# Gram matrix accumulation in the whitening prologue: tile width, image pairing and evacuation from PSUM

A Trainium2 kernel in raw Bass, reviewed for correctness before it was run.

## The reference

~~~python
import numpy as np
import jax
import jax.numpy as jnp
def _softmax(x, axis=-1):
    return jax.nn.softmax(x, axis=axis)
def _gelu(x):
    return jax.nn.gelu(x, approximate=True)
def _silu(x):
    return jax.nn.silu(x)
def _sigmoid(x):
    return jax.nn.sigmoid(x)
def _layernorm(x, axis=-1, eps=1e-05):
    m = jnp.mean(x, axis=axis, keepdims=True)
    v = jnp.var(x, axis=axis, keepdims=True)
    return (x - m) / jnp.sqrt(v + eps)
def _scatter_add(tgt, idx, src, axis=0):
    return tgt.at[idx].add(src)
def _segment_sum(src, seg, n):
    return jax.ops.segment_sum(src, seg, n)
kernel_name = 'mk_conv_attn_hybrid_d2_conv_nhwc256_r4_900e4d'
def setup_inputs(seed: int=0):
    np.random.seed(seed)
    _w = jnp.asarray
    def _rec_inputs():
        import jax
        import jax.numpy as jnp
        _gk = jax.random.key(seed)
        x = -8.268e-05 + 0.9999 * jax.random.normal(jax.random.fold_in(_gk, 1), (16, 56, 56, 64), jnp.float32)
        return x
    x = _rec_inputs()
    def _L0_conv_setup():
        import jax, jax.numpy as jnp
        import numpy as np
        EPS = 1e-05
        M_PER_GROUP = 16
        ITER_NUM = 5
        def _iter_norm_whiten(x, gamma, beta):
            B, H, W, C = x.shape
            g = C // M_PER_GROUP
            m = M_PER_GROUP
            N = B * H * W
            xt = jnp.transpose(x, (3, 0, 1, 2)).reshape(C, N)
            mu = jnp.mean(xt, axis=1, keepdims=True)
            f = xt - mu
            fg = f.reshape(g, m, N)
            cov = jnp.einsum('gmn,gkn->gmk', fg, fg) / (jnp.float32(N) - 1.0)
            eye = jnp.eye(m, dtype=x.dtype)
            cov = (1.0 - EPS) * cov + EPS * eye
            trace = jnp.trace(cov, axis1=1, axis2=2)[:, None, None]
            sigma = cov / trace
            P = jnp.broadcast_to(eye, (g, m, m))
            for _ in range(ITER_NUM):
                P = (3.0 * P - P @ P @ P @ sigma) / 2.0
            wm = P / jnp.sqrt(trace)
            f_hat = jnp.einsum('gmk,gkn->gmn', wm, fg).reshape(C, B, H, W)
            out = jnp.transpose(f_hat, (1, 2, 3, 0))
            return gamma * out + beta
        key = jax.random.key(seed)
        k1, = jax.random.split(key, 1)
        x = jax.random.normal(k1, (16, 56, 56, 64), dtype=jnp.float32)
        gamma = jnp.ones((1, 1, 1, 64), dtype=jnp.float32)
        beta = jnp.zeros((1, 1, 1, 64), dtype=jnp.float32)
        return {'x': x, 'gamma': gamma, 'beta': beta}
    _L0_conv_all = _L0_conv_setup()
    _L0_conv_in = {k: v for k, v in _L0_conv_all.items() if k in ('gamma', 'beta')}
    del _L0_conv_all
    def _L1_attn_setup():
        import jax, jax.numpy as jnp
        import numpy as np
        WINDOW = 16
        EPS = 1e-05
        key = jax.random.key(seed)
        k1, = jax.random.split(key, 1)
        x = jax.random.normal(k1, (2, 4096, 64), dtype=jnp.float32)
        gamma = jnp.ones((64,), dtype=jnp.float32)
        beta = jnp.zeros((64,), dtype=jnp.float32)
        return {'x': x, 'gamma': gamma, 'beta': beta}
    _L1_attn_all = _L1_attn_setup()
    _L1_attn_in = {k: v for k, v in _L1_attn_all.items() if k in ('gamma', 'beta')}
    del _L1_attn_all
    def _L1_ffn_setup():
        import jax, jax.numpy as jnp
        import numpy as np
        NUM_EXPERTS = 8
        TOP_K = 2
        B, S, D = (8, 2048, 64)
        def _moe(tokens, router_w, w1, b1, w2, b2):
            N = tokens.shape[0]
            E = router_w.shape[0]
            logits = tokens.astype(jnp.float32) @ router_w.astype(jnp.float32).T
            probs = jax.nn.softmax(logits, axis=-1)
            rw, re = jax.lax.top_k(probs, TOP_K)
            if TOP_K > 1:
                rw = rw / jnp.maximum(rw.sum(-1, keepdims=True), 1e-12)
            rw = rw.astype(tokens.dtype)
            combine = jnp.zeros((N, E), tokens.dtype).at[jnp.arange(N)[:, None], re].set(rw)
            out = tokens
            for e in range(E):
                h = jax.nn.gelu(tokens @ w1[e] + b1[e], approximate=False)
                y = h @ w2[e] + b2[e]
                out = out + combine[:, e:e + 1] * y
            return out
        key = jax.random.key(seed)
        ks = jax.random.split(key, 4)
        scale = 1.0 / np.sqrt(D).astype(np.float32)
        return {'input_embeddings': jax.random.normal(ks[0], (B, S, D), jnp.float32), 'router_w': jax.random.normal(ks[1], (NUM_EXPERTS, D), jnp.float32) * scale, 'w1': jax.random.normal(ks[2], (NUM_EXPERTS, D, D), jnp.float32) * scale, 'b1': jnp.zeros((NUM_EXPERTS, D), jnp.float32), 'w2': jax.random.normal(ks[3], (NUM_EXPERTS, D, D), jnp.float32) * scale, 'b2': jnp.zeros((NUM_EXPERTS, D), jnp.float32)}
    _L1_ffn_all = _L1_ffn_setup()
    _L1_ffn_in = {k: v for k, v in _L1_ffn_all.items() if k in ('router_w', 'w1', 'b1', 'w2', 'b2')}
    del _L1_ffn_all
    return {'x': x, 'L0_conv_gamma': _L0_conv_in['gamma'], 'L0_conv_beta': _L0_conv_in['beta'], 'L1_attn_gamma': _L1_attn_in['gamma'], 'L1_attn_beta': _L1_attn_in['beta'], 'L1_ffn_router_w': _L1_ffn_in['router_w'], 'L1_ffn_w1': _L1_ffn_in['w1'], 'L1_ffn_b1': _L1_ffn_in['b1'], 'L1_ffn_w2': _L1_ffn_in['w2'], 'L1_ffn_b2': _L1_ffn_in['b2']}
def reference(x, L0_conv_gamma, L0_conv_beta, L1_attn_gamma, L1_attn_beta, L1_ffn_router_w, L1_ffn_w1, L1_ffn_b1, L1_ffn_w2, L1_ffn_b2):
    import jax
    import jax.numpy as jnp
    def _L0_conv_ref(x, gamma, beta):
        import jax, jax.numpy as jnp
        import numpy as np
        EPS = 1e-05
        M_PER_GROUP = 16
        ITER_NUM = 5
        def _iter_norm_whiten(x, gamma, beta):
            B, H, W, C = x.shape
            g = C // M_PER_GROUP
            m = M_PER_GROUP
            N = B * H * W
            xt = jnp.transpose(x, (3, 0, 1, 2)).reshape(C, N)
            mu = jnp.mean(xt, axis=1, keepdims=True)
            f = xt - mu
            fg = f.reshape(g, m, N)
            cov = jnp.einsum('gmn,gkn->gmk', fg, fg) / (jnp.float32(N) - 1.0)
            eye = jnp.eye(m, dtype=x.dtype)
            cov = (1.0 - EPS) * cov + EPS * eye
            trace = jnp.trace(cov, axis1=1, axis2=2)[:, None, None]
            sigma = cov / trace
            P = jnp.broadcast_to(eye, (g, m, m))
            for _ in range(ITER_NUM):
                P = (3.0 * P - P @ P @ P @ sigma) / 2.0
            wm = P / jnp.sqrt(trace)
            f_hat = jnp.einsum('gmk,gkn->gmn', wm, fg).reshape(C, B, H, W)
            out = jnp.transpose(f_hat, (1, 2, 3, 0))
            return gamma * out + beta
        return _iter_norm_whiten(x, gamma, beta)
    def _L1_attn_ref(x, gamma, beta):
        import jax, jax.numpy as jnp
        import numpy as np
        WINDOW = 16
        EPS = 1e-05
        B, N, D = x.shape
        w = WINDOW
        W = 2 * w + 1
        scale = D ** (-0.5)
        kv_pad = jnp.pad(x, ((0, 0), (w, w), (0, 0)))
        idx = jnp.arange(N)[:, None] + jnp.arange(W)[None, :]
        windows = kv_pad[:, idx]
        scores = jnp.einsum('bnd,bnwd->bnw', x, windows) * scale
        attn = jax.nn.softmax(scores, axis=-1)
        out = jnp.einsum('bnw,bnwd->bnd', attn, windows)
        mu = jnp.mean(out, axis=-1, keepdims=True)
        var = jnp.var(out, axis=-1, keepdims=True)
        out = (out - mu) * jax.lax.rsqrt(var + EPS) * gamma + beta
        return out
    def _L1_ffn_ref(input_embeddings, router_w, w1, b1, w2, b2):
        import jax, jax.numpy as jnp
        import numpy as np
        NUM_EXPERTS = 8
        TOP_K = 2
        B, S, D = (8, 2048, 64)
        def _moe(tokens, router_w, w1, b1, w2, b2):
            N = tokens.shape[0]
            E = router_w.shape[0]
            logits = tokens.astype(jnp.float32) @ router_w.astype(jnp.float32).T
            probs = jax.nn.softmax(logits, axis=-1)
            rw, re = jax.lax.top_k(probs, TOP_K)
            if TOP_K > 1:
                rw = rw / jnp.maximum(rw.sum(-1, keepdims=True), 1e-12)
            rw = rw.astype(tokens.dtype)
            combine = jnp.zeros((N, E), tokens.dtype).at[jnp.arange(N)[:, None], re].set(rw)
            out = tokens
            for e in range(E):
                h = jax.nn.gelu(tokens @ w1[e] + b1[e], approximate=False)
                y = h @ w2[e] + b2[e]
                out = out + combine[:, e:e + 1] * y
            return out
        b, s, d = input_embeddings.shape
        tokens = input_embeddings.reshape(b * s, d)
        return _moe(tokens, router_w, w1, b1, w2, b2).reshape(b, s, d)
    def _gn(v, G=32, eps=1e-05):
        B_, H_, W_, C_ = v.shape
        g = v.reshape(B_, H_, W_, G, C_ // G)
        m = jnp.mean(g, axis=(1, 2, 4), keepdims=True)
        s = jnp.var(g, axis=(1, 2, 4), keepdims=True)
        return ((g - m) / jnp.sqrt(s + eps)).reshape(v.shape)
    def _ln_c(v, eps=1e-06):
        m = jnp.mean(v, axis=-1, keepdims=True)
        s = jnp.var(v, axis=-1, keepdims=True)
        return (v - m) / jnp.sqrt(s + eps)
    def _ln_t(v, eps=1e-05):
        m = jnp.mean(v, axis=-1, keepdims=True)
        s = jnp.var(v, axis=-1, keepdims=True)
        return (v - m) / jnp.sqrt(s + eps)
    def _to_tokens(v):
        B_, H_, W_, C_ = v.shape
        return v.reshape(B_, H_ * W_, C_)
    def _from_tokens(t, like):
        return t.reshape(like.shape)
    x = _L0_conv_ref(x, L0_conv_gamma, L0_conv_beta)
    t = _to_tokens(x)
    t = t + _L1_attn_ref(_ln_t(t), L1_attn_gamma, L1_attn_beta)
    t = t + _L1_ffn_ref(_ln_t(t), L1_ffn_router_w, L1_ffn_w1, L1_ffn_b1, L1_ffn_w2, L1_ffn_b2)
    x = _from_tokens(t, x)
    return x
_drawn_inputs = setup_inputs
def setup_inputs(seed=0):
    import zlib
    import numpy as np
    out = dict(_drawn_inputs(seed))
    spreads = {'L0_conv_gamma': (1.0, 0.2),
     'L0_conv_beta': (0.0, 0.1),
     'L1_attn_gamma': (1.0, 0.2),
     'L1_attn_beta': (0.0, 0.1),
     'L1_ffn_b1': (0.0, 0.505),
     'L1_ffn_b2': (0.0, 0.322)}
    factors = {}
    for name, (base, spread) in spreads.items():
        noise = np.random.default_rng([zlib.crc32(name.encode()), seed]).standard_normal(out[name].shape)
        drawn = base * np.exp(spread * noise) if base else spread * noise
        out[name] = jnp.asarray(drawn.astype(out[name].dtype))
    for name, factor in factors.items():
        out[name] = (out[name] * factor).astype(out[name].dtype)
    return out
~~~

## The kernel before

This version passed the check below.

Parts that the change does not touch are left out, as marked.

~~~python
import concourse.bass as bass
from concourse import mybir
from contextlib import ExitStack
H = 2
BLK = 64
NB = 7
CH = NB * BLK
C = 64
WIN = 16
KEYS = BLK + 2 * WIN
E = 8
PARTS = 3
CP = 32
M_GROUP = 16
ITERS = 5
EPS_W = 1e-5
EPS_LN = 1e-5
SLOT2 = [0, 1, 0, 1, 0, 1, 2]
SLOT3 = [0, 1, 2, 0, 1, 2, 3]
NX = 4
ROUTE_GEXP = 3
def hybrid_kernel(nc, x, g0, b0, g1, b1v, rw, w1, b1, w2, b2, k_eye, k_fold, k_group, k_block, k_band,
                  k_rank, k_sel, out):
    f32, bf16, f32r = mybir.dt.float32, mybir.dt.bfloat16, mybir.dt.float32r
    ALU, ACT, AX = mybir.AluOpType, mybir.ActivationFunctionType, mybir.AxisListType
    IMGS, HH, WW, _ = x.shape
    NP = IMGS // H
    TOK = HH * WW
    CPI = TOK // CH
    G = NP * CPI
    N = IMGS * TOK
    PTOK = H * TOK // 128
    assert CPI == 7 and G % 2 == 0 and NP >= NX and PTOK * 128 == H * TOK
    SCALE = float(C) ** -0.5
    x_flat = x.rearrange("i a b c -> (i a b c)")
    x_pairs = x_flat.rearrange("(n p f) -> n p f", n=NP, p=128)
    x_chunks = x_flat.rearrange("(h g b p c) -> h g p b c", h=H, g=G, b=NB, p=BLK)
    out_chunks = out.rearrange("i a b c -> (i a b c)").rearrange("(h g b p c) -> h g p b c", h=H, g=G, b=NB, p=BLK)
    spill = nc.dram_tensor("tn_spill", (G, 128, CH), f32).ap()
    ctx = ExitStack()
    with ctx:
        def sb(name, shape, dt=f32):
            return ctx.enter_context(nc.sbuf_tensor(name, shape, dt))
        def pb(name, shape):
            return ctx.enter_context(nc.psum_tensor(name, shape, f32))
        def sem(name):
            return ctx.enter_context(nc.semaphore(name))
# ... lines 48 to 66 left out
        ARENA = 9016
        arena = sb("arena", [128, ARENA])
        logits = sb("logits", [128, NB * CPI, E])
        def carve(at, shape, dt=f32, rows=128, base=arena, size=ARENA):
# ... lines 71 to 83 left out
            return view
        x1 = carve([0], [NX, PTOK * C], base=resid, size=G * CH)
        at = [4 * CH]
        colsum = carve(at, [NP, C])
        colsum2 = carve(at, [2, C])
        gram = carve(at, [C])
        srow = carve(at, [C])
        scol = carve(at, [1])
# ... lines 92 to 123 left out
        with nc.sbuf_tensor("yb", [128, 7, CH], f32) as yb:
# ... lines 125 to 139 left out
        p2 = pb("p2", [128, 512])
        p34 = pb("p34", [128, 2, 512])
        p56 = pb("p56", [128, 2, 512])
        p7 = pb("p7", [128, 512])
        s_const, s_weights, s_x1 = sem("consts_in"), sem("weights_in"), [sem(f"x1_in{i}") for i in range(NX)]
        s_zero, s_prep, s_prep_pool = sem("zeroed"), sem("prep_done"), sem("prep_pool")
        s_gram, s_colsum = sem("gram_done"), sem("colsum_done")
        s_cd, s_cp, s_ca = sem("chain_dve"), sem("chain_pe"), sem("chain_act")
        s_x2 = [sem(f"x2_in{i}") for i in range(7)]
# ... lines 149 to 168 left out
        def walk(eng, step, period, chunks, skew, after=lambda c: None):
            assert chunks % period == 0 and skew <= period
            for c in range(period):
                step(c, c, lambda d, c=c: d <= c)
# ... lines 173 to 184 left out
        def route_image(g, c):
            im = g // 7 - (1 if c == 6 else 2)
            return im if 0 <= im < NP - 1 and c != 5 else None
        blk = ctx.enter_context(nc.Block())
        @blk.sync
        def _(sp):
            for n in range(NX):
                sp.dma_start(x1[:, n, :], x_pairs[n]).then_inc(s_x1[n], 16)
            for dst, src in ((eye[:, :], k_eye), (fold, k_fold), (group, k_group),
                             (block, k_block), (band[:, :], k_band),
# ... lines 195 to 199 left out
                sp.dma_start(dst, src).then_inc(s_const, 16)
            for n in range(NX, NP):
                sp.wait_ge(s_gram, n + 1 - NX)
                sp.wait_ge(s_colsum, n + 1 - NX)
                sp.dma_start(x1[:, n % NX, :], x_pairs[n]).then_inc(s_x1[n % NX], 16)
            def step(g, c, has):
                if has(0):
# ... lines 207 to 227 left out
            for k in range(3):
                spilled = sum(1 for c in range(7) if SLOT2[c] == k) * NP
                sp.wait_ge(s_sp[k], 16 * spilled)
            sp.wait_ge(s_s, G)
# ... lines 232 to 322 left out
        def _(act):
# ... lines 324 to 332 left out
            def step(g, c, has):
# ... lines 334 to 350 left out
                if has(1):
                    q, cq = g - 1, prv(c, 1)
                    wait(act, s_xnt, q + 1)
                    wait(act, s_s, q - 1)
                    if isinstance(q, int) and q == 0:
                        act.wait_ge(s_zero, 2)
                    if cq < 6:
# ... lines 358 to 361 left out
                    for h in range(H):
                        r = slice(64 * h, 64 * h + 64)
                        last = a.activation(qry[r, SLOT2[cq], :, 64 * h:64 * h + 64], p2[r, 0:CH].rearrange("p (b q) -> p b q", b=NB), ACT.Copy)
                    last.then_inc(s_xnts, 1)
                if has(3):
                    q = g - 3
# ... lines 368 to 371 left out
                if has(2):
# ... lines 373 to 375 left out
                    for k, (lo, n) in enumerate(((0, 4), (4, 3))):
                        last = a.activation(v_s[:, lo:lo + n, :, 0:C],
                                            p56[0:KEYS, k, 0:n * 128].rearrange("p (b h c) -> p b h c", b=n, h=H),
                                            ACT.Copy)
                    last.then_inc(s_vs, 1)
                if has(5):
                    q, sl = g - 5, SLOT2[prv(c, 5)]
# ... lines 383 to 394 left out
                im = image_routed(g, c)
                if c == ROUTE_GEXP and im is not None:
                    wait(act, s_gap, im + 1)
                    a.activation(top[:, 3, :], top[:, 2, :], ACT.Exp).then_inc(s_gexp, 1)
# ... lines 399 to 404 left out
                if has(2):
                    q = g - 2
                    wait(act, s_s, q + 1)
                    a.activation(prob[:, :, :].rearrange("p b q -> p (b q)"),
                                 p34[0:KEYS].rearrange("p a n -> p (a n)")[:, 0:NB * H * BLK], ACT.Exp, scale=SCALE).then_inc(s_p, 1)
            cur = {}
            def spill_count(q, cq, per, uses):
                return cur["i"](cq) * per + uses
            def image_routed(g, c):
                return route_image(g, c) if isinstance(g, int) else cur["period"] - (1 if c == 6 else 2)
            for g in range(14):
                step(g, g % 7, lambda d, g=g: d <= g)
            with act.Fori(2, G // 7) as i:
                for c in range(7):
                    cur["i"] = lambda cq, c=c: i if cq <= c else i - 1
                    cur["period"] = i
                    step(i * 7 + c, c, lambda d: True)
            def gelu(g, c, j):
                u = g * 4 + j
                wait(act, s_h, u + 1)
                wait(act, s_gm, u - 1)
                a.activation(hid[:, j % 2, :].rearrange("p (h n) -> p h n", h=H),
                             (p34 if j % 2 == 0 else p56)[:, :, 0:CH], ACT.Gelu, bias=b1_s[:, j:j + 1]).then_inc(s_g, 1)
            def double(g, c):
                wait(act, s_cts, g + 1)
                wait(act, s_l2, 4 * (g - 1))
                a.activation(ct_s[H * CP:, c, :], ct_s[0:H * CP, c, :], ACT.Copy).then_inc(s_ctd, 1)
            def high(g, c):
                if isinstance(g, int) and g >= G:
                    return
                n = cur["round"](g)
                wait(act, s_td[c], 32 * n)
                wait(act, s_h, 4 * (g - 1))
                a.activation(thl[:, c], tdup[:, c].rearrange("p (h n) -> p h n", h=H), ACT.Copy).then_inc(s_hi, 1)
            def step3(g, c, has, i, first=0):
                if has(0):
                    for j in range(first, 2):
                        gelu(g, c, j)
                if has(1):
                    wait(act, s_l2, 4 * g)
                    wait(act, s_tt, g - 1)
                    a.activation(y3, p2[:, 0:CH], ACT.Copy).then_inc(s_y3s, 1)
                if has(0):
                    if not (isinstance(g, int) and g + 1 >= G):
                        cur["round"] = lambda _: (i + 1 if c == 0 else i + 2)
                        high(g + 1, 1 - c)
                    gelu(g, c, 2)
                    gelu(g, c, 3)
                    if not (isinstance(g, int) and g + 1 >= G):
                        double(g + 1, 1 - c)
            cur["round"] = lambda _: 1
            for c in range(7):
                step(G + c, c, lambda d, c=c: d > c)
                if c == 3:
                    act.wait_ge(s_t2, G)
                    high(0, 0)
                    a.preload_act_table_set("gelu_and_others")
                if c == 4:
                    act.wait_ge(s_zero, 3)
                    double(0, 0)
                if c == 5:
                    gelu(0, 0, 0)
            step3(0, 0, lambda d: d <= 0, 0, first=1)
            step3(1, 1, lambda d: d <= 1, 0)
            step3(2, 0, lambda d: True, 1)
            act.wait_ge(s_gap, NP)
            a.activation(top[:, 3, :], top[:, 2, :], ACT.Exp).then_inc(s_gexp, 1)
            step3(3, 1, lambda d: True, 1)
            with act.Fori(2, G // 2 - 1) as i:
                step3(i * 2, 0, lambda d: True, i)
                step3(i * 2 + 1, 1, lambda d: True, i)
            step3(G - 2, 0, lambda d: True, G // 2 - 1)
            step3(G - 1, 1, lambda d: True, G // 2 - 1)
            step3(G, 0, lambda d: d > 0, G // 2)
        @blk.vector
        def _(dve):
            v = nc.vector
            n_cd = [0]
            def link(ins):
                n_cd[0] += 1
                ins.then_inc(s_cd, 1)
                dve.wait_ge(s_cd, n_cd[0])
            for n in range(NP):
                dve.wait_ge(s_x1[n % NX], 16 * (n // NX + 1))
                v.tensor_reduce(colsum[:, n, :], x1[:, n % NX, :].rearrange("p (t c) -> p c t", c=C), AX.X, ALU.add).then_inc(s_colsum, 1)
            dve.wait_ge(s_colsum, NP)
            for k in range(2):
                last = v.tensor_reduce(colsum2[:, k, :], colsum.rearrange("p n c -> p c n"), AX.X, ALU.add)
            link(last)
            dve.wait_ge(s_gram, NP)
            link(v.tensor_copy(gram, p34[:, 0, 0:C]))
            dve.wait_ge(s_cp, 1)
            v.tensor_copy(scol, p2[:, C:C + 1])
            link(v.tensor_copy(srow, p2[:, 0:C]))
            v.tensor_scalar(neg_mean[:, :], scol, -1.0 / N, None, ALU.mult)
            link(v.tensor_scalar(outer, srow, scol, -1.0 / N, ALU.mult, ALU.mult))
            link(v.tensor_tensor(outer, outer, p2[:, 2 * C:3 * C], ALU.add))
            link(v.tensor_tensor(outer, outer, block, ALU.mult))
            link(v.scalar_tensor_tensor(covd[0:64], eye[0:64, 0:64], EPS_W, outer[0:64], ALU.mult, ALU.add))
            link(v.tensor_tensor(p15[0:64], covd[0:64], eye[0:64, 0:64], ALU.mult))
            link(v.tensor_reduce(small1[0:64, 1:2], p15[0:64], AX.X, ALU.add))
            dve.wait_ge(s_cp, 2)
            link(v.tensor_copy(small1[0:64, 0:1], p7[0:64, 0:1]))
            link(v.reciprocal(small1[0:64, 2:3], small1[0:64, 0:1]))
            link(v.tensor_scalar(psig[0:64, 1, :], covd[0:64], small1[0:64, 2:3], None, ALU.mult))
            link(v.tensor_scalar(p15[0:64], eye[0:64, 0:64], 1.5, None, ALU.mult))
            link(v.scalar_tensor_tensor(psig[0:64, 0, :], psig[0:64, 1, :], -0.5, p15[0:64], ALU.mult, ALU.add))
            for it in range(ITERS - 1):
                dve.wait_ge(s_cp, 3 + 2 * it)
                v.tensor_scalar(p15[0:64], psig[0:64, 0, :], 1.5, None, ALU.mult)
                link(v.tensor_copy(pq[0:64].rearrange("p a b -> p (a b)"), p2[0:64, 0:2 * C]))
                dve.wait_ge(s_cp, 4 + 2 * it)
                link(v.scalar_tensor_tensor(psig[0:64, 0, :], p7[0:64, 0:C], -0.5, p15[0:64], ALU.mult, ALU.add))
            dve.wait_ge(s_ca, 3)
            link(v.tensor_tensor(small1[0:64, 5:6], small1[0:64, 0:1], small1[0:64, 4:5], ALU.mult))
            link(v.scalar_tensor_tensor(small1[0:64, 6:7], small1[0:64, 5:6], -0.5, small1[0:64, 4:5], ALU.mult, ALU.mult))
            link(v.scalar_tensor_tensor(small1[0:64, 7:8], small1[0:64, 6:7], 1.5, small1[0:64, 4:5], ALU.add, ALU.mult))
            link(v.tensor_scalar(rmat[0:64], psig[0:64, 0, :], small1[0:64, 7:8], None, ALU.mult))
            link(v.tensor_tensor(rmat[0:64], rmat[0:64], gam0, ALU.mult))
            v.tensor_tensor(w1_lo[:, :], w1_f, w1_hi[:, :].bitcast(f32), ALU.subtract)
            dve.wait_ge(s_cp, 3 + 2 * (ITERS - 1))
            dve.wait_ge(s_zero, 1)
            v.tensor_copy(white[0:64, 0, :], p2[0:64, 0:C])
            dve.wait_ge(s_prep_pool, 4 * PARTS - 1)
            v.tensor_copy(white[64:128, 1, :], p2[64:128, 0:C]).then_inc(s_prep, 1)
            T = NB * CPI
            def route(im, k):
                if k == 12:
                    wait(dve, s_gexp, im + 1)
                else:
                    wait(dve, s_top, im * 17 + (k + 1 if k < 12 else k))
                val = pick[:, 2]
                r = 0 if k < 6 else 1
                def over_e(x):
                    return x.unsqueeze(2).to_broadcast([128, T, E])
                if k in (0, 6):
                    ins = v.tensor_reduce(top[:, r, :], val, AX.X, ALU.max)
                if k in (1, 7):
                    ins = v.tensor_tensor(pick[:, r], val, over_e(top[:, r, :]), ALU.is_equal)
                if k in (2, 8):
                    ins = v.tensor_tensor(pick[:, r], pick[:, r], rank[:, :].unsqueeze(1).to_broadcast([128, T, E]), ALU.mult)
                if k in (3, 9):
                    ins = v.tensor_reduce(top[:, 4, :], pick[:, r], AX.X, ALU.max)
                if k in (4, 10):
                    ins = v.tensor_tensor(pick[:, r], pick[:, r], over_e(top[:, 4, :]), ALU.is_equal)
                if k == 5:
                    ins = v.scalar_tensor_tensor(val, pick[:, 0], -1e30, val, ALU.mult, ALU.add)
                if k == 11:
                    v.tensor_tensor(top[:, 2, :], top[:, 1, :], top[:, 0, :], ALU.subtract).then_inc(s_gap, 1)
                    return
                if k == 12:
                    ins = v.tensor_scalar(top[:, 0, :], top[:, 3, :], 1.0, None, ALU.add)
                if k == 13:
                    ins = v.reciprocal(top[:, 1, :], top[:, 0, :])
                if k == 14:
                    ins = v.tensor_tensor(top[:, 2, :], top[:, 3, :], top[:, 1, :], ALU.mult)
                if k == 15:
                    ins = v.tensor_tensor(pick[:, 0], pick[:, 0], over_e(top[:, 1, :]), ALU.mult)
                if k == 16:
                    ins = v.tensor_tensor(pick[:, 1], pick[:, 1], over_e(top[:, 2, :]), ALU.mult)
                if k == 17:
                    v.tensor_tensor(comb[:, bass.ds(im * (T * E), T * E)].rearrange("p (t e) -> p t e", e=E),
                                    pick[:, 0], pick[:, 1], ALU.add).then_inc(s_comb, 1)
                    return
                ins.then_inc(s_top, 1)
            def per_block(x):
                return x.unsqueeze(2).to_broadcast([128, NB, C])
            def step(g, c, has):
                lo, hi = norms(has)
                ybc = yb[:, c].rearrange("p (b c) -> p b c", b=NB)
                sl3, sl4 = SLOT2[prv(c, 3)], SLOT2[prv(c, 4)]
                ab = slice(0 if has(0) else 1, 2 if has(4) else 1)
                two = slice(0 if has(0) else 2, 3 if has(4) else 1, 2)
                if has(0):
                    wait(dve, s_ys, g + 1)
                    for b in range(NB):
                        last = v.bn_stats(st[:, 0, b, :], ybc[:, b, :])
                if has(4):
                    wait(dve, s_t2, g - 3)
                    for b in range(NB):
                        last = v.bn_stats(st[:, 1, b, :], t_s[:, sl4, b, :])
                if lo < hi:
                    last.then_inc(s_v, 1)
                    wait(dve, s_v, g * 4 + 1)
                    v.tensor_tensor(sm[:, 0, two, :], st[:, ab, :, 1], st[:, ab, :, 4], ALU.add)
                    v.tensor_tensor(sm[:, 1, two, :], st[:, ab, :, 1], st[:, ab, :, 4], ALU.subtract)
                    v.tensor_tensor(sm[:, 2, two, :], st[:, ab, :, 2], st[:, ab, :, 5], ALU.add).then_inc(s_v, 1)
                if has(3):
                    wait(dve, s_sq, g - 2)
                    v.tensor_reduce(sm[:, 0, 1, :], sq[:, :, 0:C], AX.X, ALU.add)
                    v.tensor_scalar(sm[:, 1, 1, :], sq[:, :, C], EPS_LN, None, ALU.mult)
                if lo < hi:
                    wait(dve, s_v, g * 4 + 2)
                    v.tensor_scalar(sm[:, 3, two, :], sm[:, 0, two, :], 0.5, None, ALU.mult)
                    v.tensor_tensor(sm[:, 4, two, :], sm[:, 1, two, :], sm[:, 1, two, :], ALU.mult).then_inc(s_v, 1)
                    wait(dve, s_v, g * 4 + 3)
                    v.scalar_tensor_tensor(sm[:, 4, two, :], sm[:, 4, two, :], C / 4.0, sm[:, 2, two, :], ALU.mult, ALU.add).then_inc(s_v, 1)
                if has(3):
                    v.scalar_tensor_tensor(sm[:, 5, 1, :], sm[:, 0, 1, :], 1.0 / C, sm[:, 1, 1, :], ALU.mult, ALU.add)
                if lo < hi:
                    wait(dve, s_v, g * 4 + 4)
                    v.tensor_scalar(sm[:, 5, two, :], sm[:, 4, two, :], 1.0 / C, EPS_LN, ALU.mult, ALU.add).then_inc(s_w, 1)
                im = route_image(g, c) if isinstance(g, int) else cur["period"] - (1 if c == 6 else 2)
                routed = None if im is None or c == 5 else 3 * ((c + 1) % 7)
# ... lines 609 to 636 left out
                if has(4):
                    wait(dve, s_tc, g - 3)
                    v.tensor_tensor(tn_s[:, sl4], tn_s[:, sl4], per_block(sm[:, 9, 2, :]), ALU.mult).then_inc(s_tn, 1)
                if has(6) and prv(c, 6) == 6:
                    wait(dve, s_ls, g - 5)
                    v.tensor_copy(pick[:, 2], logits[:, :, :]).then_inc(s_top, 1)
# ... lines 643 to 650 left out
                wait(dve, s_ct, g + 1)
                v.tensor_copy(ct_s[0:H * CP, c, :], p7[0:H * CP, 0:CH]).then_inc(s_cts, 1)
            def low(g, c):
                wait(dve, s_hi, g + 1)
                v.tensor_tensor(thl[64:128, c], tdup[64:128, c].rearrange("p (h n) -> p h n", h=H),
                                thl[64:128, c].bitcast(f32), ALU.subtract).then_inc(s_lo, 1)
            def parts_step(g, c, k):
                src = comb[:, bass.ds(g * (NB * E), NB * E)].rearrange("p (b e) -> p b e", b=NB)
                parts = cparts[:, c].rearrange("p (b k e) -> p k b e", b=NB, k=CP // E)
                if k == 0:
                    wait(dve, s_ct, g - 1)
                    v.tensor_scalar(parts[:, 0], src, 1.0, None, ALU.mult).then_inc(s_cs, 1)
                else:
                    wait(dve, s_cs, g * 4 + k)
                if k == 1:
                    v.tensor_tensor(cr, src, parts[:, 0], ALU.subtract).then_inc(s_cs, 1)
                if k == 2:
                    v.tensor_copy(parts[:, 1], cr).then_inc(s_cs, 1)
                if k == 3:
                    v.tensor_tensor(cf, cr, parts[:, 1], ALU.subtract).then_inc(s_cs, 1)
                if k == 4:
                    v.tensor_copy(parts[:, 2], cf).then_inc(s_cpt, 1)
            def gate(g, c, j):
                u = g * 4 + j
                wait(dve, s_g, u + 1)
                wait(dve, s_c, u + 1)
                wait(dve, s_l2, u - 1)
                v.tensor_tensor(gated[:, j % 2, :].rearrange("p (h n) -> p h n", h=H),
                                hid[:, j % 2, :].rearrange("p (h n) -> p h n", h=H),
                                p01[:, :, 0:CH], ALU.mult).then_inc(s_gm, 1)
            def step3(g, c, has, more=True, routing=((), (), (), ())):
                if has(0):
                    for j in range(4):
                        if more and j < 2:
                            parts_step(g + 1, 1 - c, 2 * j)
                            parts_step(g + 1, 1 - c, 2 * j + 1)
                        if j == 2:
                            if more:
                                parts_step(g + 1, 1 - c, 4)
                                low(g + 1, 1 - c)
                            if has(1):
                                finish(g - 1, 1 - c)
                        if j == 3 and more:
                            ct_copy(g + 1, 1 - c)
                        gate(g, c, j)
                        for k in routing[j]:
                            route(NP - 1, k)
                elif has(1):
                    finish(g - 1, 1 - c)
            def finish(q, cq):
                wait(dve, s_tt, q + 1)
                stored(dve, q, cq)
                v.tensor_tensor(fin[:, cq, :], p7[:, 0:CH], resid[:, bass.ds(q * CH, CH)], ALU.add).then_inc(s_fin, 1)
            def stored(eng, q, cq):
                if isinstance(q, int):
                    wait(eng, s_out[cq], 32 * (q // 2))
                else:
                    wait(eng, s_out[cq], 32 * cur["fin"])
            for c in range(7):
                if c == 4:
                    ct_copy(0, 0)
                step(G + c, c, lambda d, c=c: d > c)
                if c == 3:
                    dve.wait_ge(s_zero, 3)
                    dve.wait_ge(s_comb, NP - 2)
                    for k in range(5):
                        parts_step(0, 0, k)
                    low(0, 0)
            dve.wait_ge(s_comb, NP - 1)
            dve.wait_ge(s_res, G)
            for g in range(4):
                routing = [(4 * g + j,) for j in range(4)] if g < 3 else [(12, 13), (14, 15), (16,), (17,)]
                step3(g, g % 2, lambda d, g=g: d <= g, routing=routing)
            dve.wait_ge(s_comb, NP)
            with dve.Fori(2, G // 2 - 1) as i:
                cur["fin"] = i - 1
                step3(i * 2, 0, lambda d: True)
                cur["fin"] = i
                step3(i * 2 + 1, 1, lambda d: True)
            step3(G - 2, 0, lambda d: True)
            step3(G - 1, 1, lambda d: True, more=False)
            step3(G, 0, lambda d: d > 0, more=False)
        @blk.tensor
        def _(pe):
            t = nc.tensor
            for n in range(NP):
                pe.wait_ge(s_x1[n % NX], 16 * (n // NX + 1))
                for k in range(PTOK):
                    hh = (n * PTOK + k) % 2
                    tile = x1[:, n % NX, k * C:(k + 1) * C]
                    last = t.matmul(p34[64 * hh:64 * hh + 64, 0, 0:C], tile, tile,
                                    start=(n * PTOK + k < 2), stop=(n * PTOK + k >= NP * PTOK - 2))
                last.then_inc(s_gram, 1)
            pe.wait_ge(s_const, 16 * 11)
            pe.wait_ge(s_zero, 1)
            pe.wait_ge(s_cd, 2)
            t.matmul(p2[:, 0:C], ones, colsum2[:, 0, :], start=True, stop=True)
            t.matmul(p2[:, C:C + 1], colsum2.rearrange("p a b -> p (a b)"), ones[:, 0:1], start=True, stop=True)
            t.matmul(p2[:, 2 * C:3 * C], fold, gram, start=True, stop=True).then_inc(s_cp, 1)
            pe.wait_ge(s_cd, 9)
            t.matmul(p7[0:64, 0:1], group, small1[0:64, 1:2], start=True, stop=True).then_inc(s_cp, 1)
            for it in range(ITERS - 1):
                pe.wait_ge(s_cd, 14 + 2 * it)
                t.matmul(p2[0:64, 0:2 * C], psig[0:64, 0, :], psig[0:64].rearrange("p a b -> p (a b)"),
                         start=True, stop=True).then_inc(s_cp, 1)
                pe.wait_ge(s_cd, 15 + 2 * it)
                t.matmul(p7[0:64, 0:C], pq[0:64, 0, :], pq[0:64, 1, :], start=True, stop=True).then_inc(s_cp, 1)
            pe.wait_ge(s_cd, 14 + 2 * (ITERS - 1) + 5)
            t.matmul(p2[:, 0:C], fold[0:64, :], rmat[0:64], start=True, stop=True).then_inc(s_cp, 1)
            def flip(dst, src, weights, width=BLK, blocks=range(NB)):
                for b in blocks:
                    for h in range(H):
                        last = t.matmul(dst[64 * h:64 * h + 64, b * width:(b + 1) * width], src[:, b * BLK:(b + 1) * BLK],
                                        weights[:, h * width:(h + 1) * width], start=True, stop=True)
                return last
            def to_paired(dst, src):
                for b in range(NB // 2):
                    t.transpose(dst[:, b * 128:(b + 1) * 128], src[:, b * 128:(b + 1) * 128], eye[:, :])
                return flip(dst, src, eye, blocks=[NB - 1])
            def from_paired(dst, src, weights, width, bias=None):
                def product(region, stationary, moving, m):
                    if bias is not None:
                        t.matmul(region, ones_h[:, 0:m], bias[:, 0:m], start=True, stop=False)
                    return t.matmul(region, stationary, moving, start=bias is None, stop=True)
                for b in range(NB // 2):
                    product(dst[:, b * 2 * width:(b + 1) * 2 * width], src[:, b * 128:(b + 1) * 128], weights, 128)
                for h in range(H):
                    last = product(dst[64 * h:64 * h + 64, (NB - 1) * width:NB * width], src[:, (NB - 1) * BLK:CH],
                                   weights[:, h * width:(h + 1) * width], 64)
                return last
            def step(g, c, has):
                if has(0):
                    pe.wait_ge(s_x2[c], 32 * (g // 7 + 1) if isinstance(g, int) else 32 * (cur["i"] + 1))
                    wait(pe, s_tnts, g - 5)
                    to_paired(p01[:, 0], x2[:, SLOT3[c], :]).then_inc(s_xt, 1)
                if has(6):
                    q, sl = g - 6, SLOT2[prv(c, 6)]
                    wait(pe, s_tnts, q + 1)
                    wait(pe, s_xnts, min(g - 1, G) if isinstance(g, int) else g - 1)
                    wait(pe, s_ls, q)
                    from_paired(p2[:, CH:], tnt_s[:, sl, :], router[:, :, :].rearrange("p h e -> p (h e)"), E).then_inc(s_l, 1)
                if has(0):
                    if isinstance(g, int) and g == 0:
                        pe.wait_ge(s_prep, 1)
                    wait(pe, s_ys, g)
                    wait(pe, s_xts, g + 1)
                    from_paired(p01[:, 1], xt_s[:, :], white[:, :, :].rearrange("p h c -> p (h c)"), C,
                                bias=bet0_rows).then_inc(s_y, 1)
                if has(1):
                    q = g - 1
                    wait(pe, s_xn, q + 1)
                    wait(pe, s_xnts, q)
                    wait(pe, s_ls, g - 5)
                    flip(p2, xn_s[:, :, :].rearrange("p b c -> p (b c)"), eye).then_inc(s_xnt, 1)
                if has(3):
                    q = g - 3
                    wait(pe, s_pm, q + 1)
                    wait(pe, s_vs, q + 1)
                    wait(pe, s_t, q)
                    for b in range(NB):
                        for h in range(H):
                            last = t.matmul(p7[64 * h:64 * h + 64, b * (C + 1):(b + 1) * (C + 1)],
                                            prob[:, b, 64 * h:64 * h + 64], v_s[:, b, h, :], start=True, stop=True)
                    last.then_inc(s_o, 1)
                if has(2):
                    q, cq = g - 2, prv(c, 2)
                    wait(pe, s_kts, q + 2 if has(1) else q + 1)
                    wait(pe, s_vs, q)
                    for b in range(NB):
                        last = t.transpose(p56[0:KEYS, b // 4, (b % 4) * 128:(b % 4 + 1) * 128],
                                           keys_t[:, cq, b * BLK:b * BLK + KEYS], eye[:, :])
                    last.then_inc(s_vt, 1)
                if has(5):
                    q, sl = g - 5, SLOT2[prv(c, 5)]
                    wait(pe, s_tn, q + 1)
                    if has(0):
                        wait(pe, s_xts, g + 1)
                    else:
                        wait(pe, s_tnts, q)
                    to_paired(p01[:, 0], tn_s[:, sl].rearrange("p b c -> p (b c)")).then_inc(s_tnt, 1)
                if has(2):
# ... lines 832 to 834 left out
                    for b in range(NB):
                        last = t.matmul(p34[0:KEYS, b // 4, (b % 4) * 128:(b % 4 + 1) * 128],
                                        keys_t[:, cq, b * BLK:b * BLK + KEYS], qry[:, SLOT2[cq], b, :],
                                        start=True, stop=True)
                    last.then_inc(s_s, 1)
            cur = {}
            for c in range(7):
# ... lines 842 to 846 left out
            def comb_t(g, c):
# ... lines 848 to 852 left out
                for h in range(H):
                    last = t.matmul(p7[CP * h:CP * h + CP, (NB - 1) * BLK:CH], cparts[:, c, (NB - 1) * CP:NB * CP],
                                    eye_h[:, 64 * h:64 * h + 64], start=True, stop=True)
                last.then_inc(s_ct, 1)
            def first_layer(g, c, j):
                u = g * 4 + j
                bank = p34 if j % 2 == 0 else p56
                if j == 0:
                    wait(pe, s_lo, g + 1)
                wait(pe, s_g, u - 1)
                for k, w in enumerate((w1_hi, w1_lo)):
                    for h in range(H):
                        last = t.matmul(bank[:, h, 0:CH], w[:, 128 * j:128 * (j + 1)], thl[:, c, h, :],
                                        start=(k == 0), stop=(k == 1))
                last.then_inc(s_h, 1)
            def spread(g, c, j):
                u = g * 4 + j
# ... lines 870 to 872 left out
                for h in range(H):
                    last = t.matmul(p01[:, h, 0:CH], selector[:, (4 * h + j) * 128:(4 * h + j + 1) * 128],
                                    ct_s[:, c, :], start=True, stop=True)
                last.then_inc(s_c, 1)
            def second_layer(g, c, j):
                u = g * 4 + j
# ... lines 879 to 885 left out
                for h in range(H):
                    last = t.matmul(p2[64 * h:64 * h + 64, 0:CH], w2_s[:, j, :], gated[:, j % 2, h * CH:(h + 1) * CH],
                                    start=False, stop=(j == 3))
                last.then_inc(s_l2, 1)
            def back(g, more):
                wait(pe, s_y3s, g + 1)
# ... lines 892 to 894 left out
            def step3(g, c, has, more=True, first=0):
                for j in range(4):
                    if has(0) and j >= first:
                        first_layer(g, c, j)
                    if j == 3 and has(0) and more:
                        comb_t(g + 1, 1 - c)
                    if j < 2:
                        if has(1):
                            second_layer(g - 1, 1 - c, j + 2)
                    else:
                        if j == 2 and has(1):
                            back(g - 1, has(0))
                        if has(0):
# ... lines 908 to 931 left out
_INS = ['x', 'L0_conv_gamma', 'L0_conv_beta', 'L1_attn_gamma', 'L1_attn_beta', 'L1_ffn_router_w', 'L1_ffn_w1',
        'L1_ffn_b1', 'L1_ffn_w2', 'L1_ffn_b2']
def _constants(n_tokens):
# ... lines 935 to 938 left out
    block = np.tile(grp * f((1.0 - EPS_W) / (n_tokens - 1.0)), (2, 1))
# ... lines 940 to 946 left out
    return {"eye": np.eye(128, dtype=f), "fold": np.tile(eye64, (2, 2)), "group": grp, "block": block,
            "band": band, "rank": np.arange(E, 0, -1).astype(f), "sel": sel.reshape(128, -1)}
def kernel(**inputs):
# ... lines 950 to 958 left out
    for name, a in named.items():
        a = _np.ascontiguousarray(a)
        arrays[f"in_{name}_dram"] = a
        args.append(nc.dram_tensor(f"in_{name}_dram", a.shape, _mybir.dt.from_np(a.dtype), kind="ExternalInput").ap())
    args.append(nc.dram_tensor("out_0_dram", shape, _mybir.dt.float32, kind="ExternalOutput").ap())
# ... lines 964 to 967 left out
~~~

## The change

The covariance pass used 64-column tiles and sent alternate tokens to the two partition halves of a PSUM bank, so each matmul filled only half of the array's columns. The new form views two adjacent `x1` slots as one row and multiplies 128-column tiles, two tokens at a time, into a 128 by 128 product. The two diagonal 64 by 64 blocks of that product hold the same partial Gram matrices as before. They are copied into `gram`, and the existing `fold` matmul adds them. This halves the number of Gram matmuls and keeps the slot handshake with the loads.

~~~diff
--- before.py
+++ after.py
@@ -491,9 +491,10 @@
             for k in range(2):
                 last = v.tensor_reduce(colsum2[:, k, :], colsum.rearrange("p n c -> p c n"), AX.X, ALU.add)
             link(last)
             dve.wait_ge(s_gram, NP)
-            link(v.tensor_copy(gram, p34[:, 0, 0:C]))
+            v.tensor_copy(gram[0:64], p34[0:64, 0, 0:C])
+            link(v.tensor_copy(gram[64:128], p34[64:128, 0, C:2 * C]))
             dve.wait_ge(s_cp, 1)
             v.tensor_copy(scol, p2[:, C:C + 1])
             link(v.tensor_copy(srow, p2[:, 0:C]))
             v.tensor_scalar(neg_mean[:, :], scol, -1.0 / N, None, ALU.mult)
@@ -732,16 +733,19 @@
             step3(G, 0, lambda d: d > 0, more=False)
         @blk.tensor
         def _(pe):
             t = nc.tensor
-            for n in range(NP):
-                pe.wait_ge(s_x1[n % NX], 16 * (n // NX + 1))
+            for m in range(NP // 2):
+                two = x1[:, 2 * m % NX:2 * m % NX + 2, :].rearrange("p a f -> p (a f)")
                 for k in range(PTOK):
-                    hh = (n * PTOK + k) % 2
-                    tile = x1[:, n % NX, k * C:(k + 1) * C]
-                    last = t.matmul(p34[64 * hh:64 * hh + 64, 0, 0:C], tile, tile,
-                                    start=(n * PTOK + k < 2), stop=(n * PTOK + k >= NP * PTOK - 2))
-                last.then_inc(s_gram, 1)
+                    if k in (0, PTOK // 2):
+                        n = 2 * m + (k > 0)
+                        pe.wait_ge(s_x1[n % NX], 16 * (n // NX + 1))
+                    tile = two[:, k * 2 * C:(k + 1) * 2 * C]
+                    last = t.matmul(p34[:, 0, 0:2 * C], tile, tile, start=(m == 0 and k == 0),
+                                    stop=(m == NP // 2 - 1 and k == PTOK - 1))
+                    if k in (PTOK // 2, PTOK - 1):
+                        last.then_inc(s_gram, 1)
             pe.wait_ge(s_const, 16 * 11)
             pe.wait_ge(s_zero, 1)
             pe.wait_ge(s_cd, 2)
             t.matmul(p2[:, 0:C], ones, colsum2[:, 0, :], start=True, stop=True)
~~~

## The check

The check is the build for the chip, then a run in the instruction-level simulator with its race detector on. The run must end, and the outputs must be finite and agree with the reference within bounds. The ways it can end:

A. it passes
B. a data race: two accesses to the same memory (SBUF, PSUM or DRAM) that nothing orders, a PSUM bank conflict among them
C. a semaphore race: a wait that different increments can meet, or an increment or clear that is not ordered with a wait and can change what the wait sees
D. deadlock or hang: instructions wait on each other for ever, whether the build finds the cycle, the simulator stops, or the run times out
E. NaN or inf turns up in an output or on the way
F. wrong values: finite, but they differ from the reference by more than the check allows
G. a read of memory that was never written or still holds another tile's data, or an access out of bounds
H. the build refuses the kernel: no space, an operand or instruction that the hardware rules do not allow, or a check of the builder such as low-precision accumulation
I. the chip stops the program with an error

## The review, before the run

The constants are NP = 8, NX = 4, PTOK = 49, C = 64, CH = 448 and G = 56.

**Tile coverage and the straddling tile.** `two` spans 2·49·64 = 6272 columns and is cut into 49 tiles of 128. The first slot ends at column 3136. Tile 24 covers 3072 to 3199, so it takes the last token of image 2m and the first of image 2m+1. Tiles 0 to 23 stay in the first slot and tiles 25 to 48 in the second. `if k in (0, PTOK // 2)` waits at k = 0 for image 2m and at k = 24 for image 2m+1, just before tile 24 is read. No tile touches an unloaded slot.

**Slot indices.** `2 * m % NX` parses as (2m) % 4 and gives 0, 2, 0, 2. The slices are 0:2 and 2:4, inside NX. The slots are adjacent with stride PTOK·C, so `"p a f -> p (a f)"` merges. The wait values `16 * (n // NX + 1)` are 16 for images 0 to 3 and 32 for images 4 to 7, as before.

**Release of slots.** `s_gram` rises at k = 24 and k = 48, twice per m and 8 in all. After k = 24 the first slot has been fully read, and after k = 48 the second has. The load of image 4 waits for `s_gram` 1, which follows tile 24 of m = 0. The load of image 5 waits for 2, and images 6 and 7 wait for 3 and 4. Each load overwrites a slot only after its last PE read, and `s_colsum` still covers the DVE reads. The vector engine's `dve.wait_ge(s_gram, NP)` still means the last matmul.

**Deadlock.** The first increment now needs image 1 as well as image 0, but images 0 to 3 are loaded without waiting on PE. Image 5, needed at tile 24 of m = 2, depends on `s_gram` 2 from m = 0 and on `s_colsum` 2 from the reductions over images 0 and 1. There is no cycle.

**PSUM group.** The output `p34[:, 0, 0:2 * C]` is 128 fp32 columns, 512 bytes of one 2 KiB bank. There is one start at m = 0, k = 0 and one stop at m = 3, k = 48. That start covers all four quadrants, and no other visible group uses the bank during the pass. This satisfies the accumulation rule on the Trainium skill's PSUM page.

**Values.** Rows 0–63 with columns 0–63 hold the even tokens, and rows 64–127 with columns 64–127 hold the odd ones. The linear token index in tile (m, k) is 98m + 2k plus the half, which matches the old parity `(n * PTOK + k) % 2`. The two partial sums take the same terms in the same order. `fold` is `np.tile(eye64, (2, 2))`, so `fold` times `gram` sums the halves on both. The off-diagonal blocks are finite and never read.

**Evacuation.** The second copy correctly reads `C:2 * C` on partitions 64–127. Only that copy is linked, so the first one has no semaphore of its own. The copies write disjoint partitions, and PE reads `gram` after `pe.wait_ge(s_cd, 2)`. The passing code already relies on a later DVE increment in the same way. The k = 0 reduction into `colsum2` is unlinked, and `white[0:64, 0, :]` is covered by the increment on `white[64:128, 1, :]`. The number of `link` calls is unchanged, so the PE waits on 2, 9, 14 and later values still match.

**Reuse of p34.** PE writes score tiles there only after waiting for `s_cd` 2, which follows both copies.

**Builder rules.** The stationary tile is 128 by 128, the moving tile is 128 columns, and both are fp32. Each copy has one PSUM input and fp32 output, starting at partition 0 or 64. Partition slices of carved views already appear as `covd[0:64]`.

The place that deserves the least trust is tile 24 with its wait and release. The unlinked first copy comes next. The lines above close both.

A 94%, B 2%, C 1%, D 0.5%, E 0.3%, F 1%, G 0.5%, H 0.6%, I 0.1%

Forecast: A

## The result

The version passed the check.

## Which parts matter

Each of these was run through the same check:

- the change without its part at lines 495 to 495 (from `link(v.tensor_copy(gram, p34[:, 0, 0:C]))`) of the kernel before: gave wrong values ("output 0 (16, 56, 56, 64): relative error 1.437e-01 (under 2e-2 is asked for); farthest at (7, 51, 28, 55): 7.204150199890137 for 4.049378871917725")
- the change without its part at lines 736 to 743 (from `for n in range(NP):`) of the kernel before: read memory that it had not written, or went out of bounds ("RuntimeError: Attempt to read data for psum tensor p34 (id: 3) accessed memory that's uninitialized")

## Why

The change has two parts that must agree on one layout. The matmuls now leave the even-token product in rows 0–63, columns 0–63, and the odd-token product in rows 64–127, columns 64–127. The copies must take those two blocks. Both partial runs test this agreement.

**Evacuation.** With the new matmuls and the old `link(v.tensor_copy(gram, p34[:, 0, 0:C]))`, the run gave wrong values, with relative error 1.437e-01 against 2e-2. Rows 64–127 of columns 0–63 then hold products of odd tokens with even ones. These are written and finite, so nothing stops the read. The `fold` matmul adds this block to the even half, so the odd tokens' own products are missing from the covariance. The line `link(v.tensor_copy(gram[64:128], p34[64:128, 0, C:2 * C]))` avoids that.

**Accumulation.** With the new copies and the old matmuls, the simulator reported an uninitialised read of `p34`. The old form writes only columns `0:C` on each half, so `C:2 * C` was never written. The new output `p34[:, 0, 0:2 * C]` covers all 128 columns, with one start on the first matmul and one stop on the last. It is 512 bytes of a 2 KiB bank.

**Values.** Column block j of `two` is token 98m + j of the pass, and tile k holds j = 2k and 2k + 1. The halves therefore match the parity that the old `(n * PTOK + k) % 2` used, with the same terms in each half. `fold` is `np.tile(eye64, (2, 2))`, so it still sums the two halves.

**The tile across two slots.** PTOK is 49, so the first slot ends at column 3136. Tile 24 covers columns 3072 to 3199 and reads both images. `if k in (0, PTOK // 2)` places the wait for the second image before that tile. `if k in (PTOK // 2, PTOK - 1)` releases the first slot on that same tile. A wait moved to k = 25 would let tile 24 read a slot still being loaded. A release moved to k = 23 would let a later load overwrite a token that tile 24 has yet to read (both not run).

**Counts.** There are four trips of m with two increments each, so `s_gram` reaches 8, which is NP. The loads of images 4 to 7 wait for 1 to 4. Images 0 to 3 load without waiting for PE, so the first increment, which now needs two images, can always arrive. Image 5 needs `s_gram` 2, which comes from the first trip, and `s_colsum` 2, which comes from reductions over images 0 and 1.

**The link count.** One copy was replaced by two, but only the second is linked, so the numbering of `s_cd` is unchanged. `pe.wait_ge(s_cd, 2)` is met by the second copy, which follows the first on the same engine. Linking both would have let that wait pass after the first copy, before the lower half of `gram` was in place (not run).

The evidence settles the pass and the need for both parts. The exact places of the wait and the release were not varied, so those points rest on the counting above. Nothing shown measures the speed gain.

## On a chip

The first copy into `gram` has no increment of its own, and PE relies on the second copy's increment. The Trainium skill's VectorE page reports stale reads between consecutive Vector instructions without a semaphore, but it does not measure this case of a cross-engine read after a later instruction's increment. The same page's model of held instructions does bear on it: the second copy's input and output start in another quadrant than the first's, so by that model it starts only when the first has finished. That is a model, and no run on a chip is shown.

## The review in hindsight

The forecast of A was right. The deciding step was the arithmetic on tile 24: columns 3072 to 3199 cross the slot boundary at 3136, and both the wait and the release sit at k = 24. The second deciding step was the block layout, "The second copy correctly reads `C:2 * C` on partitions 64–127". The runs with a part left out confirm it from both sides: wrong values with the old copy, and an uninitialised read with the old matmuls.

The review also saw that the `link` count had to stay the same for the later `s_cd` waits. It named tile 24 as the least trusted place, but neither partial run exercises that tile's wait or release by itself. Closing the unlinked first copy by analogy with the unlinked `colsum2` reduction is an argument from code that passed the simulator, and reaches no further than that.

## What to carry to other kernels

When a matmul is widened so that one product holds several blocks, write out which rows and columns each block occupies, and check that the evacuation reads exactly those. Reading a wrong block that is written and finite gives wrong values with no error, while the simulator reports a read of one never written. When a wider tile meets an odd count, find the tile that crosses two buffers, and check that the second buffer's wait comes before it and the first buffer's release no earlier than it. When one counted instruction becomes two, recount every later wait on that semaphore.
